# A change to a kernel

A Trainium2 kernel in raw Bass. Each change is traced through the code before it is run; then its result is given, and at the end why.

## The inputs

From the reference program:

~~~python
kernel_name = 'mk_xattn_ffn_d2_seqx_r4_fc6c06'
~~~

The reference program's inputs, by name, type and shape:

~~~text
x: float32 [128, 128, 256]
ctx_1024: float32 [128, 128, 256]
mask_1x1xSxS2_ik1: int32 [1, 1, 128, 128]
L0_xattn_w_q: float32 [256, 256]
L0_xattn_b_q: float32 [256]
L0_xattn_w_k: float32 [256, 256]
L0_xattn_b_k: float32 [256]
L0_xattn_w_v: float32 [256, 256]
L0_xattn_b_v: float32 [256]
L0_xattn_w_o: float32 [256, 256]
L0_xattn_b_o: float32 [256]
L0_ffn_Wg: float32 [256, 8]
L0_ffn_bg: float32 [8]
L0_ffn_W1: float32 [8, 256, 1024]
L0_ffn_b1: float32 [8, 1024]
L0_ffn_W2: float32 [8, 1024, 256]
L0_ffn_b2: float32 [8, 256]
L1_xattn_Wv: float32 [16, 16]
L1_xattn_Wk: float32 [16, 16]
L1_xattn_Wq: float32 [16, 16]
L1_xattn_Wo: float32 [256, 256]
L1_xattn_bo: float32 [256]
L1_ffn_W_fc: float32 [1024, 256]
L1_ffn_W_proj: float32 [256, 1024]
~~~

## The kernel

This version passes the check below. Parts that the changes do not touch are left out, as marked.

~~~python
from contextlib import ExitStack
import concourse.bass as bass
from concourse import mybir
F32 = mybir.dt.float32
F16 = mybir.dt.float16
BF16 = mybir.dt.bfloat16
I32 = mybir.dt.int32
U32 = mybir.dt.uint32
ALU = mybir.AluOpType
ACT = mybir.ActivationFunctionType
AX = mybir.AxisListType
P = 128
S = 128
D = 256
KB = D // P
HEADS = 16
DK = D // HEADS
PAIR = 2
QB = HEADS // 2
EXP = 8
HID = 1024
HB = HID // P
EPS = 1e-5
LN_X, CTX_X, W_X, QK_X, Y_X, H_X = 10, 6, 8, 6, 6, 6
PARTS = 3
CHUNKS = 4
CH = 4
LOOP = 4
def p2(e):
    return float(2.0 ** e)
class Unit:
    def __init__(self, base, off):
        self.base, self.off = base, off
# ... lines 34 to 40 left out
    def __init__(self, sem, per=1, count=None):
        self.sem, self.per, self.count = sem, per, count
    def wait(self, eng, unit, k=None):
# ... lines 44 to 83 left out
class Bank:
    def __init__(self, users, count):
        self.users, self.count = users, count
        self.at = {u[0]: i for i, u in enumerate(users)}
    def wait(self, eng, name, unit):
        n = self.at[name]
        step = unit.off + self.users[n][1]
        for m in range(n - 1, n - 1 - 8 * len(self.users), -1):
            _, lag, freed, k = self.users[m % len(self.users)]
# ... lines 93 to 97 left out
class Kit:
    def __init__(self, nc, ctx, stage, whole=None):
        self.nc, self.ctx, self.stage, self.whole, self.sems = nc, ctx, stage, whole or self, []
    def sb(self, name, shape, dt):
        return self.ctx.enter_context(self.nc.sbuf_tensor(f"{self.stage}_{name}", shape, dt))
    def ps(self, name):
        return self.ctx.enter_context(self.nc.psum_tensor(f"{self.stage}_{name}", [P, 512], F32))
    def sem(self, name):
        self.whole.sems.append(self.nc.alloc_semaphore(name=f"{self.stage}_{name}"))
        return self.whole.sems[-1]
    def end_phase(self):
        self.nc.clear_and_free_semaphores(self.sems)
        self.nc.all_engine_barrier()
    def sig(self, name, per=1, count=None):
        return Sig(self.sem(name), per, count)
    def dsig(self, name, n=1):
        return DmaSig([self.sem(f"{name}_a"), self.sem(f"{name}_b")], n)
def three_passes(eng, out, l_hi, l_lo, r_hi, r_lo, start, stop):
# ... lines 116 to 244 stand in the diff
        self.st = [k.sb(f"{name}_st{i}", [P, PAIR, 6], F32) for i in range(2)]
        self.mv = [k.sb(f"{name}_mv{i}", [P, PAIR, 2], F32) for i in range(2)]
        self.ve = [k.sb(f"{name}_ve{i}", [P, PAIR], F32) for i in range(2)]
        self.rs = [k.sb(f"{name}_rs{i}", [P, PAIR], F32) for i in range(2)]
        self.xn = [k.sb(f"{name}_xn{i}", [P, PAIR, D], F32) for i in range(2)]
# ... lines 250 to 271 left out
        g.tensor_tensor(self.rs[s][:, :], self.ve[s][:, :], self.c["minus_half"][:, :],
                        ALU.pow).then_inc(self.s_rs.sem, 1)
# ... lines 274 to 290 left out
def v4(t):
    return t.rearrange("p (b n) -> p b n", b=KB)
def attention(nc, k0, c, w, io, n_seq, first, glog_top=None, idx_d=None):
# ... lines 294 to 297 left out
    with ctx:
# ... lines 299 to 307 left out
        qS = four("qS", [P, QB, PAIR * S], F16)
        kS = four("kS", [P, QB, PAIR * S], F16)
        vx = four("vx", [P, PAIR, HEADS, 2 * DK], F32)
# ... lines 311 to 319 left out
        x1 = two("x1", [P, PAIR, D], F32)
        hT = two("hT", [P, 2, KB, PAIR * S], F16)
        gl = two("gl", [P, PAIR, EXP], F32)
        g8 = two("g8", [P, PAIR, EXP], F32)
        i8 = k.sb("i8", [P, EXP], U32)
        qkd = [nc.dram_tensor(f"qk_scratch{int(first)}{i}", (4, D, PAIR * S), F16, kind="Internal").ap() for i in range(2)]
        ring = [k.ps(f"ring{i}") for i in range(3)]
        sb_ = [k.ps(f"score{i}") for i in range(2)]
# ... lines 328 to 334 stand in the diff
        d_q, d_k, d_x1, d_h = k.dsig("d_q"), k.dsig("d_k"), k.dsig("d_x1"), k.dsig("d_h")
        d_stq, d_stk = k.dsig("d_stq", 6), k.dsig("d_stk", 6)
# ... lines 337 to 339 left out
        s_q, s_k, s_v, s_qh, s_ql, s_kh, s_kl, s_ve = (g(n) for n in "s_q s_k s_v s_qh s_ql s_kh s_kl s_vev".split())
        NC = PAIR * CHUNKS
# ... lines 342 to 356 left out
        with nc.Block() as block:
            @block.sync
            def _(sp):
# ... lines 360 to 391 left out
                def stack(u, done, dst, parts):
                    for hh in range(2):
                        for i, part in enumerate(parts):
                            src = part.rearrange("(b h d) n -> h d b n", h=2, d=DK)[hh]
                            at = 64 * hh + DK * i
                            done.inc(sp.dma_start(dst[u.slot4][at:at + DK, :, :], src), u)
                def stack_q(u):
                    d_q.wait(sp, u)
                    s_st.wait(sp, u.back(4))
                    hi, lo = qkd[u.slot][0], qkd[u.slot][1]
                    stack(u, d_stq, qS, (hi, hi, lo))
                def stack_k(u):
                    if first:
                        d_k.wait(sp, u)
                        hi, lo = qkd[u.slot][2], qkd[u.slot][3]
                    else:
                        hi, lo = io["ct"][u.no][0], io["ct"][u.no][1]
                    s_st.wait(sp, u.back(4))
                    stack(u, d_stk, kS, (hi, lo, hi))
                if first:
                    tasks = [(2, store_ct), (0, load), (6, store_x1), (2, store_q), (5, reload_x), (2, store_k),
                             (2, stack_q), (2, stack_k), (6, store_h)]
# ... lines 414 to 420 stand in the diff
                    d_x1.wait(sp, last)
# ... lines 422 to 424 left out
                if first:
                    sp.wait_ge(s_idx, 1)
                    sp.dma_start(idx_d, i8[0:n_seq, 0:2]).then_inc(s_idxd, 16)
                    sp.wait_ge(s_idxd, 16)
# ... lines 429 to 438 stand in the diff
                    s = u.slot
# ... lines 440 to 442 left out
                    part = [m3[s][:, :, 16 * i:16 * i + 16] for i in range(PARTS)]
# ... lines 444 to 468 left out
            def _(pe):
                pe.wait_ge(s_init, N0)
                ident = c["ident"][:, :]
# ... lines 472 to 512 left out
                    project(u, ring[2], lambda u: xT[u.slot], "wq", "bq", c["ones10"]).then_inc(s_q.sem, 1)
# ... lines 514 to 516 left out
                    project(u, ring[0], lambda u: cT[u.slot4], "wk", "bk", c["ones6"]).then_inc(s_k.sem, 1)
# ... lines 518 to 520 left out
                    project_rows(u, ring[2], lambda u: cT[u.slot4], "wv", "bv", c["ones6"]).then_inc(s_v.sem, 1)
# ... lines 522 to 600 left out
                    project_rows(u, ring[1], lambda u: yT[u.slot], "wo", "bo", c["ones6"]).then_inc(s_o.sem, 1)
# ... lines 602 to 628 left out
            def _(act):
# ... lines 630 to 651 left out
                def copy_v(u):
                    s_v.wait(act, u)
                    s_av.wait(act, u.back(4))
                    act.activation(vx[u.slot4][:, :, :, 0:DK],
                                   ring[2][:, :].rearrange("p (a h d) -> p a h d", a=PAIR, d=DK), ACT.Copy,
                                   scale=p2(-CTX_X - W_X)).then_inc(s_ve.sem, 1)
# ... lines 658 to 669 left out
                def copy_y(a):
                    def go(u):
                        s_av.wait(act, u, CHUNKS * (a + 1))
                        s_yt.wait(act, u.back(2), a + 1)
                        act.activation(yE[u.slot][:, a, :], avb[:, :], ACT.Copy).then_inc(s_ye.sem, 1)
                    return go
                def copy_gate(u):
                    s_g.wait(act, u)
                    s_g8.wait(act, u.back(2))
                    act.activation(gl[u.slot][:, :, :], ring[1][:, 0:PAIR * EXP].rearrange("p (a n) -> p a n", a=PAIR),
                                   ACT.Copy, scale=p2(-LN_X - W_X)).then_inc(s_gl.sem, 1)
# ... lines 681 to 684 left out
                for part in range(NC):
                    n = (part + T_FIRST) % NC
                    tasks += [(lag_t(n), expo(n))] + items[part]
# ... lines 688 to 694 stand in the diff
                        for f, ago in freed:
                            f.wait(v, u.back(ago))
                        v.scalar_tensor_tensor(out=slot_of(dst, u)[:, w0 + 1, :, :], in0=v4(src), scalar=scale,
                                               in1=slot_of(dst, u)[:, w0, :, :], op0=ALU.mult,
                                               op1=ALU.subtract).then_inc(done.sem, 1)
                    return go
                lo_x = lo_part(s_xl, ring[1][:, :], xT, 0, s_xh, [(s_q, 2)], 1.0)
                lo_c = lo_part(s_cl, ring[2][:, :], cT, 0, s_ch, [(s_v, 4), (d_ct, 4)], p2(CTX_X))
# ... lines 703 to 748 left out
                def top(u):
# ... lines 750 to 762 left out
                for part in range(NC):
# ... lines 764 to 840 stand in the diff
                                                           skip_runtime_bounds_check_because="VectorE has clamped them")
    return dict(enumerate(values, first))
def experts(nc, k0, c, w, io, n_seq, gate):
    units = n_seq // PAIR
    NC = PAIR * 2 * 2
    with ExitStack() as ctx:
        k = Kit(nc, ctx, f"{k0.stage}_loop", k0.whole)
        two = lambda name, shape, dt: [k.sb(f"{name}{i}", shape, dt) for i in range(2)]
# ... lines 849 to 859 left out
        s_m1, s_ge, s_hi, s_lo, s_m2 = (k.sig(f"m_{n}", NC) for n in "m1 ge hi lo m2".split())
        s_t, s_x2 = k.sig("m_t", 3 * PAIR), k.sig("m_x2", PAIR)
        x1v = io["x1"].rearrange("(u a) s d -> u s a d", a=PAIR)
        x2v = io["x2"].rearrange("(u a) s d -> u s a d", a=PAIR)
        with nc.Block() as block:
            @block.sync
            def _(sp):
                def load(u):
                    s_m1.wait(sp, u.back(2))
                    d_h.inc(sp.dma_start(hT[u.slot][:, :, :, :], io["h"][u.no]), u)
                    s_t.wait(sp, u.back(2))
                    d_x.inc(sp.dma_start(x1[u.slot][:, :, :], x1v[u.no]), u)
                def store(u):
                    s_x2.wait(sp, u)
                    d_o.inc(sp.dma_start(x2v[u.no], x2[u.slot][:, :, :]), u)
                run_steps(sp, [(0, load), (3, store)], units, 3)
                for s in range(2):
                    d_o.wait(sp, Unit(0, units - 2 + s))
# ... lines 878 to 929 left out
            def _(act):
                e_now = {}
                def read(u):
                    e_now.update(read_experts(nc, act, w["idx"], u, 0))
                def gelu(n):
                    a, ex, half = n // 4, n // 2 % 2, n % 2
                    def go(u):
                        s_m1.wait(act, u, n + 1)
                        s_lo.wait(act, u, n + 1 - NH)
                        e = e_now[2 * a + ex]
                        for j in range(4):
                            i = act.activation(hf[n % NH][:, j, :], hb_[n % 4][:, j * S:(j + 1) * S], ACT.Gelu,
                                               bias=w["b1"][:, bass.ds(e * HB + (4 * half + j), 1)],
                                               scale=p2(-LN_X - W_X))
                        i.then_inc(s_ge.sem, 1)
                    return go
                run_steps(act, [(1, read)] + [(1, gelu(n)) for n in range(NC)], units, 3)
            @block.vector
            def _(v):
                def split(n):
# ... lines 950 to 959 left out
                def add(a):
                    def go(u):
# ... lines 962 to 965 left out
                        at = x1[u.slot][:, a, :]
                        for i in range(4):
                            ex, part = i // 2, i % 2
                            to, done = (sums[i][:, a, :], s_t) if i < 3 else (x2[u.slot][:, a, :], s_x2)
                            v.scalar_tensor_tensor(out=to, in0=yb[a][ex][:, part * D:(part + 1) * D],
                                                   scalar=gate[:, bass.ds(u.no * PAIR + a, 1), ex], in1=at,
                                                   op0=ALU.mult, op1=ALU.add).then_inc(done.sem, 1)
                            if i < 3:
                                s_t.wait(v, u, 3 * a + i + 1)
                            at = to
                    return go
                tasks = []
                for n in range(NC):
                    tasks.append((1, split(n)))
                    if n == 2:
                        tasks.append((2, add(1)))
# ... lines 982 to 1056 stand in the diff
    NC = HB // 2
    STEPS, BETA = 5, 0.9
    with ExitStack() as ctx:
        k = Kit(nc, ctx, f"{k0.stage}_loop", k0.whole)
        two = lambda name, shape, dt: [k.sb(f"{name}{i}", shape, dt) for i in range(2)]
        hT = two("sp_h", [P, 2, KB, PAIR * S], F16)
        x3 = two("sp_x3", [P, PAIR, D], F32)
# ... lines 1064 to 1073 left out
        s_m1, s_r, s_q, s_hi, s_lo, s_m2 = (k.sig(f"p_{n}", NC) for n in "m1 r q hi lo m2".split())
# ... lines 1075 to 1078 left out
        with nc.Block() as block:
            @block.sync
            def _(sp):
                def load(u):
                    s_m1.wait(sp, u.back(2))
                    d_h.inc(sp.dma_start(hT[u.slot][:, :, :, :], io["h3"][u.no]), u)
                    s_out.wait(sp, u.back(2))
                    d_x.inc(sp.dma_start(x3[u.slot][:, :, :], x3v[u.no]), u)
                def store(u):
                    s_out.wait(sp, u)
                    d_o.inc(sp.dma_start(outv[u.no], out[u.slot][:, :, :]), u)
                run_steps(sp, [(0, load), (3, store)], units, 3)
                for s in range(2):
                    d_o.wait(sp, Unit(0, units - 2 + s))
# ... lines 1093 to 1130 left out
            def _(act):
                def relu(n):
                    def go(u):
                        s_m1.wait(act, u, n + 1)
                        s_q.wait(act, u.back(1), n + 1)
                        act.activation(r[n][:, :, :], v4(hb_[n][:, :]), ACT.Relu, scale=p2(-LN_X - W_X)).then_inc(s_r.sem, 1)
                    return go
                def square(n):
                    def go(u):
                        s_r.wait(act, u, n + 1)
                        s_m2.wait(act, u.back(1), n + 1)
                        act.activation(fh[n][:, :, :], r[n][:, :, :], ACT.Square, scale=p2(F_X // 2)).then_inc(s_hi.sem, 1)
                    return go
                def copy_y(u):
                    s_m2.wait(act, u)
                    s_out.wait(act, u.back(2))
                    act.activation(y[u.slot][:, :, :], yb[u.slot][:, :].rearrange("p (a n) -> p a n", a=PAIR), ACT.Copy,
                                   scale=p2(-F_X - W_X)).then_inc(s_y.sem, 1)
                tasks = []
                for n in range(NC):
                    tasks += [(1, relu(n)), (1, square(n))]
                    if n == 1:
                        tasks.append((2, copy_y))
                run_steps(act, tasks, units, 3)
            @block.gpsimd
            def _(g):
                def sq(n):
                    def go(u):
                        s_r.wait(g, u, n + 1)
                        s_lo.wait(g, u.back(1), n + 1)
                        g.tensor_tensor(q[n][:, :, :], r[n][:, :, :], r[n][:, :, :], ALU.mult).then_inc(s_q.sem, 1)
                    return go
                run_steps(g, [(1, sq(n)) for n in range(NC)], units, 3)
            @block.vector
            def _(v):
# ... lines 1166 to 1172 left out
                def fire(first_step, last_step):
                    def go(u):
# ... lines 1175 to 1179 left out
                        for n in range(max(first_step, 2), last_step + 1):
                            m = yy if n == 2 else mem[:, :, :]
                            at = 1 + 3 * (n - 2)
                            s_sp.wait(v, u, at)
                            v.scalar_tensor_tensor(out=pot[:, :, :], in0=m, scalar=BETA, in1=yy, op0=ALU.mult,
                                                   op1=ALU.add).then_inc(s_sp.sem, 1)
                            s_sp.wait(v, u, at + 1)
                            v.scalar_tensor_tensor(out=mem[:, :, :], in0=m, scalar=1.0, in1=pot[:, :, :], op0=ALU.is_gt,
                                                   op1=ALU.subtract, reverse1=True).then_inc(s_sp.sem, 1)
                            s_sp.wait(v, u, at + 2)
                            v.scalar_tensor_tensor(out=cnt[:, :, :], in0=mem[:, :, :], scalar=1.0, in1=cnt[:, :, :],
                                                   op0=ALU.is_gt, op1=ALU.add).then_inc(s_sp.sem, 1)
                        if last_step == STEPS:
# ... lines 1193 to 1195 left out
                            v.scalar_tensor_tensor(out=out[u.slot][:, :, :], in0=cnt[:, :, :], scalar=1.0 / STEPS,
                                                   in1=x3[u.slot][:, :, :], op0=ALU.mult, op1=ALU.add).then_inc(s_out.sem, 1)
                    return go
                run_steps(v, [(1, low(0)), (2, fire(1, 2)), (1, low(1)), (2, fire(3, 3)), (1, low(2)), (2, fire(4, 4)),
                              (1, low(3)), (2, fire(5, 5))], units, 3)
# ... lines 1201 to 1207 stand in the diff
            io[name] = nc.dram_tensor(f"{name}_scratch", (n_seq // PAIR, P, 2, KB, PAIR * S), F16, kind="Internal").ap()
        io["ct"] = nc.dram_tensor("ct_scratch", (n_seq // PAIR, 2, D, PAIR * S), F16, kind="Internal").ap()
# ... lines 1210 to 1242 stand in the diff
    from concourse.bass_utils import run_bass_kernel_spmd as _run
    nc = _bacc.Bacc("TRN2", target_bir_lowering=False, num_devices=1)
    arrays, io = {}, {}
    short = {"ctx_1024": "ctx", "mask_1x1xSxS2_ik1": "mask"}
    for name, value in inputs.items():
        a = _np.ascontiguousarray(value)
        if name in _ROWS:
# ... lines 1250 to 1252 left out
        io[key] = nc.dram_tensor(f"in_{key}", a.shape, mybir.dt.from_np(a.dtype), kind="ExternalInput").ap()
    n_seq = io["x"].shape[0]
    io["out"] = nc.dram_tensor("out_x", tuple(io["x"].shape), F32, kind="ExternalOutput").ap()
# ... lines 1256 to 1258 left out
~~~

## The check

Each version is built for the chip and then run in the instruction-level simulator with its race detector on. The run must end, and the outputs must be finite and agree with the reference within bounds. A version can fail by a data race, a semaphore race, a deadlock, NaN or inf, wrong values, a read of memory that it has not written, or a refusal by the build. The simulator fills memory that was never written with NaN and refuses most reads of bytes that still belong to an earlier tile.

## Change 1, to the kernel above

~~~diff
--- before.py
+++ after.py
@@ -116,129 +116,118 @@
     eng.matmul(out, l_hi, r_hi, start=start, stop=False)
     eng.matmul(out, l_hi, r_lo, start=False, stop=False)
     return eng.matmul(out, l_lo, r_hi, start=False, stop=stop)
-def constants(nc, k, io):
-    c = {}
-    c["ident"] = k.sb("ident", [P, P], F32)
-    c["identb"] = k.sb("identb", [P, P], BF16)
+def together(nc, *programs):
+    with nc.Block() as block:
+        for name in ("sync", "tensor", "scalar", "vector", "gpsimd"):
+            def run(eng, parts=[p[name] for p in programs if name in p]):
+                for part in parts:
+                    part(eng)
+            {"sync": block.sync, "tensor": block.tensor, "scalar": block.scalar, "vector": block.vector,
+             "gpsimd": block.gpsimd}[name](run)
+def constants(k):
+    c = {"ident": k.sb("ident", [P, P], F32), "identb": k.sb("identb", [P, P], BF16)}
+    sel1 = k.sb("sel1", [P, HEADS, 1], BF16)
     c["sel"] = k.sb("sel", [P, HEADS, P], BF16)
     c["ones10"] = k.sb("ones10", [2, D], F16)
     c["ones6"] = k.sb("ones6", [2, D], F16)
     c["minus_half"] = k.sb("minus_half", [P, PAIR], F32)
-    s = k.sem("s_const")
-    with nc.Block() as block:
-        @block.gpsimd
-        def _(g):
-            g.memset(c["ident"][:, :], 0.0).then_inc(s, 1)
-            g.memset(c["identb"][:, :], 0.0).then_inc(s, 1)
-            g.memset(c["sel"][:, :, :], 0.0).then_inc(s, 1)
-            g.memset(c["ones10"][:, :], p2(LN_X)).then_inc(s, 1)
-            g.memset(c["ones6"][:, :], p2(CTX_X)).then_inc(s, 1)
-            g.memset(c["minus_half"][:, :], -0.5).then_inc(s, 1)
-            g.wait_ge(s, 6)
-            n = 6
-            for m in ("ident", "identb"):
-                g.affine_select(out=c[m][:, :], in_=c[m][:, :], compare_op=ALU.not_equal, fill=1.0,
-                                base=0, pattern=[[-1, P]], channel_multiplier=1).then_inc(s, 1)
+    s, s_sel = k.sem("s_const"), k.sem("s_sel")
+    zeroed = [c["ident"][:, :], c["identb"][:, :], sel1[:, :, :]]
+    c["s_ident"], c["ident_ready"] = s, len(zeroed) + 1
+    def gpsimd(g):
+        for t in zeroed:
+            g.memset(t, 0.0).then_inc(s, 1)
+        g.wait_ge(s, len(zeroed))
+        for m in ("ident", "identb"):
+            g.affine_select(out=c[m][:, :], in_=c[m][:, :], compare_op=ALU.not_equal, fill=1.0, base=0,
+                            pattern=[[-1, P]], channel_multiplier=1).then_inc(s, 1)
+        n = 0
+        for g0 in (0, 64):
+            for part in range(PARTS):
+                g.affine_select(out=sel1[:, :, 0], in_=sel1[:, :, 0], compare_op=ALU.not_equal, fill=1.0,
+                                base=-(g0 + 16 * part), pattern=[[-1, HEADS]], channel_multiplier=1).then_inc(s_sel, 1)
                 n += 1
-            for g0 in (0, 64):
-                for part in range(PARTS):
-                    g.affine_select(out=c["sel"][:, :, :], in_=c["sel"][:, :, :],
-                                    compare_op=ALU.not_equal, fill=1.0, base=-(g0 + 16 * part),
-                                    pattern=[[-1, HEADS], [0, P]], channel_multiplier=1).then_inc(s, 1)
-                    n += 1
-                    g.wait_ge(s, n)
-    return c
-def prepare_weights(nc, k, c, mats, rows):
+                g.wait_ge(s_sel, n)
+        g.memset(c["ones10"][:, :], p2(LN_X))
+        g.memset(c["ones6"][:, :], p2(CTX_X))
+        g.memset(c["minus_half"][:, :], -0.5)
+    def vector(v):
+        v.wait_ge(s_sel, 2 * PARTS)
+        v.tensor_copy(c["sel"][:, :, :], sel1[:, :, :].to_broadcast([P, HEADS, P]))
+    return c, {"gpsimd": gpsimd}, {"vector": vector}
+def weight_buffers(k, mats, rows):
     out = {}
-    jobs = []
     for name, w, tr in mats:
-        n_out, n_in = (w.shape[0], w.shape[1]) if tr else (w.shape[1], w.shape[0])
-        hi = k.sb(f"{name}_hi", [P, n_in // P, n_out], F16)
-        lo = k.sb(f"{name}_lo", [P, n_in // P, n_out], F16)
-        out[name] = (hi, lo)
+        n_out, n_in = w.shape if tr else w.shape[::-1]
+        out[name] = tuple(k.sb(f"{name}_{x}", [P, n_in // P, n_out], F16) for x in ("hi", "lo"))
     for name, b in rows:
-        out[name] = k.sb(f"{name}_rows", [2, b.shape[-1]], F16)
-    with ExitStack() as tmp:
-        kk = Kit(nc, tmp, f"{k.stage}_tmp", k.whole)
-        bank = [kk.ps(f"prep_ps{i}") for i in range(2)]
-        work = []
-        loads = []
-        for name, w, tr in mats:
-            hi, lo = out[name]
-            r, cc = w.shape
-            raw = kk.sb(f"{name}_raw", [P, r // P, cc], F32) if r >= P else None
-            loads.append((raw, w))
-            if tr:
-                for ib in range(cc // P):
-                    for ob in range(0, r // P, 4):
-                        nb = min(4, r // P - ob)
-                        work.append(("t", raw, ib, ob, nb, hi[:, ib, ob * P:(ob + nb) * P],
-                                     lo[:, ib, ob * P:(ob + nb) * P], len(loads)))
-            else:
-                for ib in range(r // P):
-                    work.append(("c", raw, ib, 0, 0, hi[:, ib, :], lo[:, ib, :], len(loads)))
-        rrow = {}
+        out[name] = k.sb(f"{name}_rows", [2, b.shape[0] * b.shape[1]], F16)
+    return out
+def prepare_weights(kk, c, out, mats, rows):
+    loads, turned, plain, biases, parts_of = [], [], [], [], {}
+    bank = [kk.ps(f"prep_ps{i}") for i in range(2)]
+    for name, w, tr in mats:
+        r, n = w.shape
+        hi, lo = out[name]
+        raw = kk.sb(f"{name}_raw", [P, r // P, n], F32)
+        loads.append((raw[:, :, :], w.rearrange("(b p) n -> p b n", p=P)))
+        if tr:
+            for ib in range(n // P):
+                for ob in range(0, r // P, 4):
+                    nb = min(4, r // P - ob)
+                    at = slice(ob * P, (ob + nb) * P)
+                    turned.append(([raw[:, ob + j, ib * P:(ib + 1) * P] for j in range(nb)], hi[:, ib, at],
+                                   lo[:, ib, at], len(loads)))
+        else:
+            plain.append((raw[:, :, :], hi[:, :, :], lo[:, :, :], len(loads)))
+    for name, b in rows:
+        r, n = b.shape
+        raw, parts = kk.sb(f"{name}_rawrow", [r, n], F32), kk.sb(f"{name}_parts", [r, 2, n], F16)
+        loads.append((raw[:, :], b))
+        biases.append((raw[:, :], parts[:, 0, :], parts[:, 1, :], len(loads)))
+        parts_of[name] = parts
+    s_ld, s_t, s_hi, s_lo, s_row = (kk.sem(f"prep_{x}") for x in ("ld", "t", "hi", "lo", "row"))
+    def jobs():
+        for n, (blocks, hi, lo, ld) in enumerate(turned):
+            yield bank[n % 2][:, 0:len(blocks) * P], hi, lo, ld, n + 1
+        for src, hi, lo, ld in plain + biases:
+            yield src, hi, lo, ld, 0
+    count = len(turned) + len(plain) + len(biases)
+    def sync(sp):
+        for to, src in loads:
+            sp.dma_start(to, src).then_inc(s_ld, 16)
+    def place_rows(g):
+        g.wait_ge(s_lo, count)
+        moves = 0
         for name, b in rows:
-            n = b.shape[-1]
-            raw = kk.sb(f"{name}_rawrow", [1, n], F32)
-            parts = kk.sb(f"{name}_parts", [1, 2, n], F16)
-            rrow[name] = (raw, parts, out[name])
-            loads.append((raw, b))
-        s_ld, s_t, s_hi, s_lo, s_row = (kk.sem(f"prep_{x}") for x in ("ld", "t", "hi", "lo", "row"))
-        tw = [w for w in work if w[0] == "t"]
-        with nc.Block() as block:
-            @block.sync
-            def _(sp):
-                for raw, w in loads:
-                    if raw.shape[0] == 1:
-                        sp.dma_start(raw[:, :], w).then_inc(s_ld, 16)
-                    else:
-                        sp.dma_start(raw[:, :, :], w.rearrange("(b p) n -> p b n", p=P)).then_inc(s_ld, 16)
-                sp.wait_ge(s_lo, len(work) + len(rows))
-                for name, b in rows:
-                    raw, parts, dst = rrow[name]
-                    for i in range(2):
-                        sp.dma_start(dst[i:i + 1, :], parts[:, i, :]).then_inc(s_row, 16)
-                sp.wait_ge(s_row, 32 * len(rows))
-            @block.tensor
-            def _(pe):
-                pe.wait_ge(s_ld, 16 * len(loads))
-                for n, (_, raw, ib, ob, nb, hi, lo, _l) in enumerate(tw):
-                    if n >= 2:
-                        pe.wait_ge(s_lo, n - 1)
-                    for j in range(nb):
-                        m = pe.transpose(bank[n % 2][:, j * P:(j + 1) * P],
-                                         raw[:, ob + j, ib * P:(ib + 1) * P], c["ident"][:, :])
-                    m.then_inc(s_t, 1)
-            ordered = tw + [w for w in work if w[0] == "c"]
-            @block.scalar
-            def _(act):
-                act.wait_ge(s_ld, 16 * len(loads))
-                for n, (kind, raw, ib, ob, nb, hi, lo, _l) in enumerate(ordered):
-                    if kind == "t":
-                        act.wait_ge(s_t, n + 1)
-                        src = bank[n % 2][:, 0:nb * P]
-                    else:
-                        src = raw[:, ib, :]
-                    act.activation(hi, src, ACT.Copy, scale=p2(W_X)).then_inc(s_hi, 1)
-                for name, b in rows:
-                    raw, parts, dst = rrow[name]
-                    act.activation(parts[:, 0, :], raw[:, :], ACT.Copy, scale=p2(W_X)).then_inc(s_hi, 1)
-            @block.vector
-            def _(v):
-                v.wait_ge(s_ld, 16 * len(loads))
-                for n, (kind, raw, ib, ob, nb, hi, lo, _l) in enumerate(ordered):
-                    v.wait_ge(s_hi, n + 1)
-                    src = bank[n % 2][:, 0:nb * P] if kind == "t" else raw[:, ib, :]
-                    v.scalar_tensor_tensor(out=lo, in0=src, scalar=p2(W_X), in1=hi, op0=ALU.mult,
-                                           op1=ALU.subtract).then_inc(s_lo, 1)
-                for n, (name, b) in enumerate(rows):
-                    raw, parts, dst = rrow[name]
-                    v.wait_ge(s_hi, len(ordered) + n + 1)
-                    v.scalar_tensor_tensor(out=parts[:, 1, :], in0=raw[:, :], scalar=p2(W_X),
-                                           in1=parts[:, 0, :], op0=ALU.mult,
-                                           op1=ALU.subtract).then_inc(s_lo, 1)
-    return out
+            r, n = b.shape
+            for i in range(2):
+                for j in range(r):
+                    g.dma_start(out[name][i:i + 1, j * n:(j + 1) * n], parts_of[name][j:j + 1, i, :]).then_inc(s_row, 16)
+                    moves += 1
+        g.wait_ge(s_row, 16 * moves)
+    def tensor(pe):
+        pe.wait_ge(c["s_ident"], c["ident_ready"])
+        for n, (blocks, hi, lo, ld) in enumerate(turned):
+            pe.wait_ge(s_ld, 16 * len(loads))
+            if n >= 2:
+                pe.wait_ge(s_lo, n - 1)
+            for j, x in enumerate(blocks):
+                m = pe.transpose(bank[n % 2][:, j * P:(j + 1) * P], x, c["ident"][:, :])
+            m.then_inc(s_t, 1)
+    def scalar(act):
+        act.wait_ge(s_ld, 16 * len(loads))
+        for src, hi, lo, ld, t in jobs():
+            if t:
+                act.wait_ge(s_t, t)
+            act.activation(hi, src, ACT.Copy, scale=p2(W_X)).then_inc(s_hi, 1)
+    def vector(v):
+        v.wait_ge(s_ld, 16 * len(loads))
+        for n, (src, hi, lo, ld, t) in enumerate(jobs()):
+            v.wait_ge(s_hi, n + 1)
+            v.scalar_tensor_tensor(out=lo, in0=src, scalar=p2(W_X), in1=hi, op0=ALU.mult,
+                                   op1=ALU.subtract).then_inc(s_lo, 1)
+    return {"sync": sync, "tensor": tensor, "scalar": scalar, "vector": vector}, {"gpsimd": place_rows}
 class Norm:
     def __init__(self, k, name, c, ticks_v, ticks_g):
         self.c, self.ticks_v, self.ticks_g = c, ticks_v, ticks_g
@@ -328,7 +317,7 @@
         tb = [k.ps(f"scoreT{i}") for i in range(2)]
         avb = k.ps("av")
         tag = "a" if first else "b"
-        s_init, N0 = k.sem("s_init"), 14
+        s_init, N0 = k.sem("s_init"), 6
         ticks_v, ticks_g, ticks_s = (k.sem(f"ticks_{e}") for e in "vgs")
         ln0, ln1 = (Norm(k, f"{n}{tag}", c, ticks_v, ticks_g) for n in ("ln0", "ln1"))
         d_x, d_c, d_xr = k.dsig("d_x"), k.dsig("d_c"), k.dsig("d_xr")
@@ -414,7 +403,6 @@
                 else:
                     tasks = [(2, stack_k), (0, load), (6, store_x1), (2, store_q), (5, reload_x), (2, stack_q),
                              (6, store_h)]
-                sp.wait_ge(s_init, N0)
                 run_steps(sp, tasks, units, DEPTH)
                 for s in range(2):
                     last = Unit(0, units - 2 + s)
@@ -429,10 +417,6 @@
             @block.gpsimd
             def _(p):
                 for t in m3:
-                    p.memset(t[:, :, :], 0.0).then_inc(s_init, 1)
-                for t in vx:
-                    p.memset(t[:, :, :, :], 1.0).then_inc(s_init, 1)
-                for t in qS + kS:
                     p.memset(t[:, :, :], 0.0).then_inc(s_init, 1)
                 p.wait_ge(s_init, N0)
                 def maxima(u):
@@ -688,7 +672,8 @@
                 run_steps(act, tasks, units, DEPTH)
             @block.vector
             def _(v):
-                v.wait_ge(s_init, N0)
+                for t in vx:
+                    v.memset(t[:, :, :, DK:2 * DK], 1.0).then_inc(s_init, 1)
                 def lo_part(done, src, dst, w0, after, freed, scale):
                     def go(u):
                         after.wait(v, u)
@@ -764,77 +749,69 @@
                     tasks += items[part] + [(3, row_max(part))]
                 tasks += [(6, top)] * first
                 run_steps(v, tasks, units, DEPTH)
-def gates(nc, k, top, gate, n_seq):
-    with ExitStack() as tmp:
-        kk = Kit(nc, tmp, f"{k.stage}_tmp", k.whole)
-        e = kk.sb("gate_e", [P, n_seq], F32)
-        d = kk.sb("gate_d", [P, n_seq], F32)
-        s = kk.sem("s_gate")
-        with nc.Block() as block:
-            @block.vector
-            def _(v):
-                v.tensor_tensor(d[:, :], top[:, :, 1], top[:, :, 0], ALU.subtract).then_inc(s, 1)
-                v.wait_ge(s, 2)
-                v.tensor_scalar(d[:, :], e[:, :], 1.0, None, ALU.add).then_inc(s, 1)
-                v.wait_ge(s, 3)
-                v.reciprocal(d[:, :], d[:, :]).then_inc(s, 1)
-                v.wait_ge(s, 4)
-                v.tensor_scalar(gate[:, :, 0], d[:, :], p2(-H_X - W_X), None, ALU.mult).then_inc(s, 1)
-                v.wait_ge(s, 5)
-                v.tensor_tensor(gate[:, :, 1], gate[:, :, 0], e[:, :], ALU.mult).then_inc(s, 1)
-            @block.scalar
-            def _(act):
-                act.wait_ge(s, 1)
-                act.activation(e[:, :], d[:, :], ACT.Exp).then_inc(s, 1)
-def prepare_experts(nc, k, c, io, idx_d, n_seq):
-    w = {"w1_hi": k.sb("w1_hi", [P, EXP, KB, HID], F16), "w1_lo": k.sb("w1_lo", [P, EXP, KB, HID], F16),
-         "w2": k.sb("w2", [P, EXP, HB, 2, D], F16),
-         "b1": k.sb("b1T", [P, EXP * HB], F32), "idx": k.sb("idx", [1, 2 * n_seq], U32)}
+def gates(kk, top, gate, n_seq):
+    e, d = kk.sb("gate_e", [P, n_seq], F32), kk.sb("gate_d", [P, n_seq], F32)
+    s = kk.sem("s_gate")
+    def vector(v):
+        v.tensor_tensor(d[:, :], top[:, :, 1], top[:, :, 0], ALU.subtract).then_inc(s, 1)
+        v.wait_ge(s, 2)
+        v.tensor_scalar(d[:, :], e[:, :], 1.0, None, ALU.add).then_inc(s, 1)
+        v.wait_ge(s, 3)
+        v.reciprocal(d[:, :], d[:, :]).then_inc(s, 1)
+        v.wait_ge(s, 4)
+        v.tensor_scalar(gate[:, :, 0], d[:, :], p2(-H_X - W_X), None, ALU.mult).then_inc(s, 1)
+        v.wait_ge(s, 5)
+        v.tensor_tensor(gate[:, :, 1], gate[:, :, 0], e[:, :], ALU.mult)
+    def scalar(act):
+        act.wait_ge(s, 1)
+        act.activation(e[:, :], d[:, :], ACT.Exp).then_inc(s, 1)
+    return {"vector": vector, "scalar": scalar}
+def expert_buffers(k, n_seq):
+    return {"w1_hi": k.sb("w1_hi", [P, EXP, KB, HID], F16), "w1_lo": k.sb("w1_lo", [P, EXP, KB, HID], F16),
+            "w2": k.sb("w2", [P, EXP, HB, 2, D], F16),
+            "b1": k.sb("b1T", [P, EXP * HB], F32), "idx": k.sb("idx", [1, 2 * n_seq], U32)}
+def prepare_experts(kk, c, w, io, idx_d):
+    SLOTS, HALVES = 4, 2
     jobs = []
     for e in range(EXP):
-        jobs.append((io["L0_ffn_W1"][e].rearrange("(b p) n -> p b n", p=P), "w1", e))
-        jobs.append((io["L0_ffn_W2"][e].rearrange("(b p) n -> p b n", p=P), "w2", e))
-    N = len(jobs)
-    with ExitStack() as tmp:
-        kk = Kit(nc, tmp, f"{k.stage}_expert", k.whole)
-        raw = [kk.sb(f"expert_raw{i}", [P, KB * HID], F32) for i in range(3)]
-        b1r = kk.sb("b1_raw", [EXP * HB, P], F32)
-        bank = kk.ps("b1_ps")
-        s_ld = [kk.sem(f"expert_ld{i}") for i in range(3)]
-        s_hi, s_lo, s_b, s_t, s_i = (kk.sem(f"expert_{x}") for x in ("hi", "lo", "b", "t", "i"))
-        def part(name, e, i):
-            return w["w2"][:, e, :, i, :] if name == "w2" else w["w1_lo" if i else "w1_hi"][:, e, :, :]
-        def view(i, name):
-            return raw[i % 3][:, :].rearrange("p (b n) -> p b n", b=KB if name == "w1" else HB)
-        with nc.Block() as block:
-            @block.sync
-            def _(sp):
-                sp.dma_start(b1r[:, :], io["L0_ffn_b1"].rearrange("e (b p) -> (e b) p", p=P)).then_inc(s_b, 16)
-                sp.dma_start(w["idx"][:, :], idx_d.rearrange("(o t) n -> o (t n)", o=1)).then_inc(s_i, 16)
-                for i, (src, name, e) in enumerate(jobs):
-                    if i >= 3:
-                        sp.wait_ge(s_lo, i - 2)
-                    sp.dma_start(view(i, name), src).then_inc(s_ld[i % 3], 16)
-            @block.tensor
-            def _(pe):
-                pe.wait_ge(s_b, 16)
-                pe.transpose(bank[:, 0:EXP * HB], b1r[:, :], c["ident"][0:EXP * HB, 0:EXP * HB]).then_inc(s_t, 1)
-            @block.scalar
-            def _(act):
-                for i, (src, name, e) in enumerate(jobs):
-                    act.wait_ge(s_ld[i % 3], 16 * (i // 3 + 1))
-                    act.activation(part(name, e, 0), view(i, name), ACT.Copy, scale=p2(W_X)).then_inc(s_hi, 1)
-            @block.vector
-            def _(v):
-                v.wait_ge(s_t, 1)
-                v.tensor_copy(w["b1"][:, :], bank[:, 0:EXP * HB])
-                v.wait_ge(s_i, 16)
-                v.tensor_scalar(w["idx"][:, :], w["idx"][:, :], EXP - 1, None, ALU.min)
-                for i, (src, name, e) in enumerate(jobs):
-                    v.wait_ge(s_hi, i + 1)
-                    v.scalar_tensor_tensor(out=part(name, e, 1), in0=view(i, name), scalar=p2(W_X),
-                                           in1=part(name, e, 0), op0=ALU.mult, op1=ALU.subtract).then_inc(s_lo, 1)
-    return w
+        for i in range(HALVES):
+            at = slice(i * KB // HALVES, (i + 1) * KB // HALVES)
+            jobs.append((io["L0_ffn_W1"][e].rearrange("(b p) n -> p b n", p=P)[:, at, :],
+                         w["w1_hi"][:, e, at, :], w["w1_lo"][:, e, at, :]))
+            at = slice(i * HB // HALVES, (i + 1) * HB // HALVES)
+            jobs.append((io["L0_ffn_W2"][e].rearrange("(b p) n -> p b n", p=P)[:, at, :],
+                         w["w2"][:, e, at, 0, :], w["w2"][:, e, at, 1, :]))
+    raw = [kk.sb(f"expert_raw{i}", [P, KB * HID // HALVES], F32) for i in range(SLOTS)]
+    b1r = kk.sb("b1_raw", [EXP * HB, P], F32)
+    bank = kk.ps("b1_ps")
+    s_ld = [kk.sem(f"expert_ld{i}") for i in range(SLOTS)]
+    s_hi, s_lo, s_b, s_t, s_i = (kk.sem(f"expert_{x}") for x in ("hi", "lo", "b", "t", "i"))
+    def view(i):
+        return raw[i % SLOTS][:, :].rearrange("p (b n) -> p b n", b=jobs[i][1].shape[1])
+    def sync(sp):
+        sp.dma_start(b1r[:, :], io["L0_ffn_b1"].rearrange("e (b p) -> (e b) p", p=P)).then_inc(s_b, 16)
+        sp.dma_start(w["idx"][:, :], idx_d.rearrange("(o t) n -> o (t n)", o=1)).then_inc(s_i, 16)
+        for i, (src, hi, lo) in enumerate(jobs):
+            if i >= SLOTS:
+                sp.wait_ge(s_lo, i - SLOTS + 1)
+            sp.dma_start(view(i), src).then_inc(s_ld[i % SLOTS], 16)
+    def tensor(pe):
+        pe.wait_ge(s_b, 16)
+        pe.transpose(bank[:, 0:EXP * HB], b1r[:, :], c["ident"][0:EXP * HB, 0:EXP * HB]).then_inc(s_t, 1)
+    def scalar(act):
+        for i, (src, hi, lo) in enumerate(jobs):
+            act.wait_ge(s_ld[i % SLOTS], 16 * (i // SLOTS + 1))
+            act.activation(hi, view(i), ACT.Copy, scale=p2(W_X)).then_inc(s_hi, 1)
+    def vector(v):
+        v.wait_ge(s_t, 1)
+        v.tensor_copy(w["b1"][:, :], bank[:, 0:EXP * HB])
+        v.wait_ge(s_i, 16)
+        v.tensor_scalar(w["idx"][:, :], w["idx"][:, :], EXP - 1, None, ALU.min)
+        for i, (src, hi, lo) in enumerate(jobs):
+            v.wait_ge(s_hi, i + 1)
+            v.scalar_tensor_tensor(out=lo, in0=view(i), scalar=p2(W_X), in1=hi, op0=ALU.mult,
+                                   op1=ALU.subtract).then_inc(s_lo, 1)
+    return {"sync": sync, "tensor": tensor, "scalar": scalar, "vector": vector}
 def read_experts(nc, eng, idx, u, first):
     at = idx[0:1, bass.ds(u.no * (2 * PAIR) + first, 2 * PAIR - first)]
     _, values = nc.values_load_multi_w_load_instructions(at, engines=[eng.engine], min_val=0, max_val=EXP - 1,
@@ -982,75 +959,66 @@
                     if n == NC - 1:
                         tasks.append((1, add(0)))
                 run_steps(v, tasks, units, 3)
-def prepare_shared_heads(nc, k, c, io, w):
-    for name, n in (("wa", P), ("wo", D)):
-        nb = 1 if name == "wa" else KB
-        w[name] = (k.sb(f"{name}2_hi", [P, nb, n], F16), k.sb(f"{name}2_lo", [P, nb, n], F16))
-    w["mask"] = k.sb("mask4", [P, CH * S], BF16)
-    w["maskT"] = k.sb("maskT4", [P, CH * S], BF16)
+def shared_head_buffers(k):
+    return {"wa": (k.sb("wa_hi", [P, 1, P], F16), k.sb("wa_lo", [P, 1, P], F16)),
+            "wo": (k.sb("wo2_hi", [P, KB, D], F16), k.sb("wo2_lo", [P, KB, D], F16)),
+            "mask": k.sb("mask4", [P, CH * S], BF16), "maskT": k.sb("maskT4", [P, CH * S], BF16)}
+def prepare_shared_heads(kk, c, w, io):
     masked = -1e20 * p2(2 * QK_X)
-    with ExitStack() as tmp:
-        kk = Kit(nc, tmp, f"{k.stage}_shared", k.whole)
-        bd = [kk.sb(f"bd{i}", [P, P], F32) for i in range(3)]
-        wo = kk.sb("wo_raw2", [P, KB, D], F32)
-        woT = kk.sb("woT2", [P, KB, D], F32)
-        mi = kk.sb("mask_int", [P, S], I32)
-        mf = kk.sb("mask_f", [P, S], F32)
-        b1, b2, b3, b4 = (kk.ps(f"sh_ps{i}") for i in range(4))
-        s_z, s_ld, s_mk, s_pe, s_v, s_a = (kk.sem(f"sh_{x}") for x in ("z", "ld", "mk", "pe", "v", "a"))
-        with nc.Block() as block:
-            @block.gpsimd
-            def _(g):
-                for t in bd:
-                    g.memset(t[:, :], 0.0).then_inc(s_z, 1)
-            @block.sync
-            def _(sp):
-                sp.dma_start(mi[:, :], io["mask"].rearrange("a b s n -> (a b s) n")).then_inc(s_mk, 16)
-                sp.wait_ge(s_z, 3)
-                for t, name in zip(bd, ("Wq", "Wk", "Wv")):
-                    for h in range(P // DK):
-                        at = slice(h * DK, (h + 1) * DK)
-                        sp.dma_start(t[at, at], io[f"L1_xattn_{name}"]).then_inc(s_ld, 16)
-                sp.dma_start(wo[:, :, :], io["L1_xattn_Wo"].rearrange("(b p) n -> p b n", p=P)).then_inc(s_ld, 16)
-            @block.tensor
-            def _(pe):
-                pe.wait_ge(s_ld, 16 * (3 * (P // DK) + 1))
-                pe.matmul(b1[:, 0:P], bd[0][:, :], bd[1][:, :], start=True, stop=True).then_inc(s_pe, 1)
-                for ib in range(KB):
-                    for ob in range(KB):
-                        m = pe.transpose(b2[:, ib * D + ob * P:ib * D + (ob + 1) * P], wo[:, ob, ib * P:(ib + 1) * P],
-                                         c["ident"][:, :])
-                m.then_inc(s_pe, 1)
-                pe.wait_ge(s_v, 1)
-                for ib in range(KB):
-                    m = pe.matmul(b3[:, ib * D:(ib + 1) * D], bd[2][:, :], woT[:, ib, :], start=True, stop=True)
-                m.then_inc(s_pe, 1)
-                pe.wait_ge(s_v, 6)
-                pe.transpose(b4[:, 0:S // 2].bitcast(BF16), w["mask"][:, 0:S], c["identb"][:, :]).then_inc(s_pe, 1)
-            @block.scalar
-            def _(act):
-                act.wait_ge(s_pe, 1)
-                act.activation(w["wa"][0][:, 0, :], b1[:, 0:P], ACT.Copy, scale=p2(W_X)).then_inc(s_a, 1)
-                act.wait_ge(s_pe, 3)
-                act.activation(w["wo"][0][:, :, :], v4(b3[:, :]), ACT.Copy, scale=p2(W_X)).then_inc(s_a, 1)
-            @block.vector
-            def _(v):
-                v.wait_ge(s_pe, 2)
-                v.tensor_copy(woT[:, :, :], v4(b2[:, :])).then_inc(s_v, 1)
-                v.wait_ge(s_mk, 16)
-                v.tensor_scalar(mf[:, :], mi[:, :], 0.0, masked, ALU.is_equal, ALU.mult).then_inc(s_v, 1)
-                v.wait_ge(s_v, 2)
-                for j in range(CH):
-                    v.tensor_copy(w["mask"][:, j * S:(j + 1) * S], mf[:, :]).then_inc(s_v, 1)
-                v.wait_ge(s_a, 1)
-                v.scalar_tensor_tensor(out=w["wa"][1][:, 0, :], in0=b1[:, 0:P], scalar=p2(W_X), in1=w["wa"][0][:, 0, :],
-                                       op0=ALU.mult, op1=ALU.subtract)
-                v.wait_ge(s_a, 2)
-                v.scalar_tensor_tensor(out=w["wo"][1][:, :, :], in0=v4(b3[:, :]), scalar=p2(W_X),
-                                       in1=w["wo"][0][:, :, :], op0=ALU.mult, op1=ALU.subtract)
-                v.wait_ge(s_pe, 4)
-                for j in range(CH):
-                    v.tensor_copy(w["maskT"][:, j * S:(j + 1) * S], b4[:, 0:S // 2].bitcast(BF16))
+    bd = [kk.sb(f"bd{i}", [P, P], F32) for i in range(3)]
+    wo = kk.sb("wo_raw2", [P, KB, D], F32)
+    woT = kk.sb("woT2", [P, KB, D], F32)
+    mi = kk.sb("mask_int", [P, S], I32)
+    mf = kk.sb("mask_f", [P, S], F32)
+    b1, b2, b3, b4 = (kk.ps(f"sh_ps{i}") for i in range(4))
+    s_z, s_ld, s_mk, s_pe, s_v, s_a = (kk.sem(f"sh_{x}") for x in ("z", "ld", "mk", "pe", "v", "a"))
+    def gpsimd(g):
+        for t in bd:
+            g.memset(t[:, :], 0.0).then_inc(s_z, 1)
+        g.dma_start(mi[:, :], io["mask"].rearrange("a b s n -> (a b s) n")).then_inc(s_mk, 16)
+        g.dma_start(wo[:, :, :], io["L1_xattn_Wo"].rearrange("(b p) n -> p b n", p=P)).then_inc(s_ld, 16)
+        g.wait_ge(s_z, 3)
+        for t, name in zip(bd, ("Wq", "Wk", "Wv")):
+            for h in range(P // DK):
+                at = slice(h * DK, (h + 1) * DK)
+                g.dma_start(t[at, at], io[f"L1_xattn_{name}"]).then_inc(s_ld, 16)
+    def tensor(pe):
+        pe.wait_ge(s_ld, 16 * (3 * (P // DK) + 1))
+        pe.matmul(b1[:, 0:P], bd[0][:, :], bd[1][:, :], start=True, stop=True).then_inc(s_pe, 1)
+        for ib in range(KB):
+            for ob in range(KB):
+                m = pe.transpose(b2[:, ib * D + ob * P:ib * D + (ob + 1) * P], wo[:, ob, ib * P:(ib + 1) * P],
+                                 c["ident"][:, :])
+        m.then_inc(s_pe, 1)
+        pe.wait_ge(s_v, 1)
+        for ib in range(KB):
+            m = pe.matmul(b3[:, ib * D:(ib + 1) * D], bd[2][:, :], woT[:, ib, :], start=True, stop=True)
+        m.then_inc(s_pe, 1)
+        pe.wait_ge(s_v, 6)
+        pe.transpose(b4[:, 0:S // 2].bitcast(BF16), w["mask"][:, 0:S], c["identb"][:, :]).then_inc(s_pe, 1)
+    def scalar(act):
+        act.wait_ge(s_pe, 1)
+        act.activation(w["wa"][0][:, 0, :], b1[:, 0:P], ACT.Copy, scale=p2(W_X)).then_inc(s_a, 1)
+        act.wait_ge(s_pe, 3)
+        act.activation(w["wo"][0][:, :, :], v4(b3[:, :]), ACT.Copy, scale=p2(W_X)).then_inc(s_a, 1)
+    def vector(v):
+        v.wait_ge(s_pe, 2)
+        v.tensor_copy(woT[:, :, :], v4(b2[:, :])).then_inc(s_v, 1)
+        v.wait_ge(s_mk, 16)
+        v.tensor_scalar(mf[:, :], mi[:, :], 0.0, masked, ALU.is_equal, ALU.mult).then_inc(s_v, 1)
+        v.wait_ge(s_v, 2)
+        for j in range(CH):
+            v.tensor_copy(w["mask"][:, j * S:(j + 1) * S], mf[:, :]).then_inc(s_v, 1)
+        v.wait_ge(s_a, 1)
+        v.scalar_tensor_tensor(out=w["wa"][1][:, 0, :], in0=b1[:, 0:P], scalar=p2(W_X), in1=w["wa"][0][:, 0, :],
+                               op0=ALU.mult, op1=ALU.subtract)
+        v.wait_ge(s_a, 2)
+        v.scalar_tensor_tensor(out=w["wo"][1][:, :, :], in0=v4(b3[:, :]), scalar=p2(W_X),
+                               in1=w["wo"][0][:, :, :], op0=ALU.mult, op1=ALU.subtract)
+        v.wait_ge(s_pe, 4)
+        for j in range(CH):
+            v.tensor_copy(w["maskT"][:, j * S:(j + 1) * S], b4[:, 0:S // 2].bitcast(BF16))
+    return {"tensor": tensor, "scalar": scalar, "vector": vector, "gpsimd": gpsimd}
 F_X = 4
 def spiking(nc, k0, c, w, io, n_seq):
     units = n_seq // PAIR
@@ -1201,7 +1169,6 @@
 def build(nc, io, n_seq=128):
     with ExitStack() as ctx:
         k = Kit(nc, ctx, "all")
-        c = constants(nc, k, io)
         for name in ("x1", "x2", "x3"):
             io[name] = nc.dram_tensor(f"{name}_scratch", (n_seq, S, D), F32, kind="Internal").ap()
         for name in ("h", "h3"):
@@ -1210,33 +1177,42 @@
         idx_d = nc.dram_tensor("idx_scratch", (n_seq, 2), U32, kind="Internal").ap()
         top = k.sb("top", [P, n_seq, 2], F32)
         gate = k.sb("gate", [P, n_seq, 2], F32)
+        c, make_constants, make_selectors = constants(k)
+        late_mats = [("wf", io["L1_ffn_W_fc"], True), ("wp", io["L1_ffn_W_proj"], True)]
+        late_rows = [("bo", io["L1_xattn_bo"]), ("b2", io["L0_ffn_b2"])]
+        w_late = weight_buffers(k, late_mats, late_rows)
+        w_late.update(shared_head_buffers(k))
         with ExitStack() as c1:
             k1 = Kit(nc, c1, "phase1")
-            w = prepare_weights(nc, k1, c, [("wq", io["L0_xattn_w_q"], True), ("wk", io["L0_xattn_w_k"], True),
-                                            ("wv", io["L0_xattn_w_v"], True), ("wo", io["L0_xattn_w_o"], True),
-                                            ("wg", io["L0_ffn_Wg"], False)],
-                                [("bq", io["L0_xattn_b_q"]), ("bk", io["L0_xattn_b_k"]), ("bv", io["L0_xattn_b_v"]),
-                                 ("bo", io["L0_xattn_b_o"]), ("bg", io["L0_ffn_bg"])])
+            mats = [("wq", io["L0_xattn_w_q"], True), ("wk", io["L0_xattn_w_k"], True), ("wv", io["L0_xattn_w_v"], True),
+                    ("wo", io["L0_xattn_w_o"], True), ("wg", io["L0_ffn_Wg"], False)]
+            biases = [("bq", io["L0_xattn_b_q"]), ("bk", io["L0_xattn_b_k"]), ("bv", io["L0_xattn_b_v"]),
+                      ("bo", io["L0_xattn_b_o"]), ("bg", io["L0_ffn_bg"])]
+            w = weight_buffers(k1, mats, biases)
+            with ExitStack() as tmp:
+                together(nc, make_constants, *prepare_weights(Kit(nc, tmp, "prep1", k1), c, w, mats, biases),
+                         make_selectors)
             attention(nc, k1, c, w, io, n_seq, True, top, idx_d)
             k1.end_phase()
-        gates(nc, k, top, gate, n_seq)
         with ExitStack() as c2:
             k2 = Kit(nc, c2, "phase2")
-            w = prepare_weights(nc, k2, c, [], [("b2", io["L0_ffn_b2"])])
-            w.update(prepare_experts(nc, k2, c, io, idx_d, n_seq))
+            w = expert_buffers(k2, n_seq)
+            w["b2"] = w_late["b2"]
+            with ExitStack() as tmp:
+                kk = Kit(nc, tmp, "prep2", k2)
+                split, rows = prepare_weights(kk, c, w_late, late_mats, late_rows)
+                together(nc, gates(kk, top, gate, n_seq), split, prepare_shared_heads(kk, c, w_late, io),
+                         prepare_experts(kk, c, w, io, idx_d), rows)
             experts(nc, k2, c, w, io, n_seq, gate)
             k2.end_phase()
         with ExitStack() as c3:
             k3 = Kit(nc, c3, "phase3")
-            w = prepare_weights(nc, k3, c, [], [("bo", io["L1_xattn_bo"])])
-            prepare_shared_heads(nc, k3, c, io, w)
-            attention(nc, k3, c, w, io, n_seq, False)
+            attention(nc, k3, c, w_late, io, n_seq, False)
             k3.end_phase()
         with ExitStack() as c4:
             k4 = Kit(nc, c4, "phase4")
-            w = prepare_weights(nc, k4, c, [("wf", io["L1_ffn_W_fc"], True), ("wp", io["L1_ffn_W_proj"], True)], [])
-            spiking(nc, k4, c, w, io, n_seq)
-_ROWS = ("L0_xattn_b_q", "L0_xattn_b_k", "L0_xattn_b_v", "L0_xattn_b_o", "L0_ffn_bg", "L1_xattn_bo", "L0_ffn_b2")
+            spiking(nc, k4, c, w_late, io, n_seq)
+_ROWS = ("L0_xattn_b_q", "L0_xattn_b_k", "L0_xattn_b_v", "L0_xattn_b_o", "L0_ffn_bg", "L1_xattn_bo")
 def kernel(**inputs):
     import numpy as _np
     import concourse.bacc as _bacc
~~~

### Trace

1. The hunks, in order.
   - `together` is new. `constants` now returns programs, with `sel1`, `s_const` and `s_sel`.
   - `prepare_weights` is split into buffers and per-engine programs: banks `prep_ps0/1`, semaphores `prep_*`.
   - In `attention`, `N0` goes from 14 to 6. The sync and vector waits on `s_init` go, the `qS`/`kS` memsets go, and the `vx` memset moves to vector and covers half.
   - `gates`, `prepare_experts` (4 raw slots, half jobs) and `prepare_shared_heads` (its DMAs now on gpsimd) become programs.
   - `build` makes late weights resident. `L0_ffn_b2` leaves `_ROWS`.

2. Constants. Three memsets bring `s` to 3, and `g.wait_ge(s, 3)` covers all three tiles. The affine_selects give 4 (ident) and 5 (identb). `ident_ready` is 3+1=4. Could identb's increment supply the 4? Both are on one queue, and the Trainium skill's PSUM page calls the GpSimd queue strict FIFO. Its GPSIMD page warns that cores are not synchronised between instructions, but completion joins all eight, and identb starts on each core after ident's share. So 4 means ident is written.

3. `sel1`: six in-place selects, each followed by `g.wait_ge(s_sel, n)` for n=1..6. Vector waits for 6, then broadcasts [128,16,1] to [128,16,128]. The condition p-h-(g0+16·part) is the old one without its zero-step dimension, so the ones fall on the same rows. `ones10`, `ones6` and `minus_half` lose their increments; their readers are in later blocks, after this block ends. The old code also handed `b1` and `maskT` on with no increment across that same boundary, so these writes rest on the block end.

4. Preparation in phase 1. Five matrices and five rows make 10 loads; every consumer waits for 160, the full total. Each 256×256 transposed matrix gives two jobs (ib=0,1, nb=2), so 8 turned jobs, plus 1 plain and 5 biases: `count`=14. Job 0 uses bank 0 and job 1 bank 1. Job 2 waits `s_lo`>=1, so job 0's split is done, and that followed scalar's read through `s_hi`>=1. Job 7 waits for 6, which frees job 5's bank. `jobs()` runs turned, plain, biases for both engines, so `s_hi`>=n+1 matches, ending at 14. `place_rows` waits `s_lo`>=14, makes 10 moves and waits 160. Nothing dangles.

5. Row shapes. `b2` is now [8,256]: raw on 8 partitions, parts [8,2,256]. Row j goes to columns j·256 of [2,2048], the flattening the [1,2048] form gave. Moves in phase 2 are 2+16=18, waited at 288. Source and destination are both F16, so GpSimd needs no cast.

6. `s_init`. The old count 14 is `m3` 2, `vx` 4, `qS` 4, `kS` 4. The new one is 2 from gpsimd and 4 from vector, total 6, so `pe.wait_ge(s_init, N0)` needs every increment. Does gpsimd's wait for 6 deadlock? Vector issues its memsets before any wait, so no. Ones go to columns 16..31 of each `vx` head, and `copy_v` writes 0..15: the bytes are disjoint and together cover the head. PE waits for both `s_init` and scalar's work.

7. Does removing the `qS`/`kS` zeros expose unwritten rows? `stack` writes `64 * hh + DK * i` for i=0..2: rows 0..47 and 64..111. Rows 48..63 and 112..127 are never written now. A score matmul over 48 rows per half does not touch them; one over 64 would read unwritten rows. The score matmul lines are left out, so the width is not shown. This stays the main uncertainty and is not counted as a fault.

8. Were the dropped waits needed otherwise? Sync's guarded its DMA writes against those memsets, now gone; slot reuse is still held by `s_st.wait(sp, u.back(4))`. Vector starts without seeing `m3` zeroed. The printed `m3` uses are gpsimd's `part`, behind gpsimd's own wait; other vector lines are left out.

9. Phase 2 queue order is gates, split, shared, experts, rows.
   - Gates: vector increments to 1, scalar's exp gives 2, vector goes on to 5.
   - Split: 4 loads, waited at 64. `wf` [1024,256] gives 2·2=4 turned jobs and `wp` [256,1024] gives 8 with nb=2; with two rows, count=14.
   - PE's `s_const`>=4 still holds, because `s_const` belongs to kit `all` and `k1.end_phase` clears only `k1`'s list.
   - Shared: `s_ld` takes 24+1 DMAs = 400, matching 16·25. gpsimd waits `s_z`>=3 before filling diagonals. `s_v` reaches 1+1+4=6, and `s_pe` and `s_a` follow 1,2,3,4 and 1,2.
   
   gpsimd's shared part waits on no later part. `rows` needs only split's `s_lo`. Every wait points to an earlier or concurrent part, so no cycle forms.

10. Expert jobs: 8·4=32. Job 0 is `W1` [128,1,1024], job 1 `W2` [128,4,256], both 4096 bytes in a slot. Job 4 waits `s_lo`>=1 (job 0 done), job 17 waits 14 (job 13 done), job 31 waits 28 (job 27 done). Scalar waits `s_ld[i%4]` at 16·(i//4+1): 16, then 80 for i=17, then 128. Only one DMA per slot semaphore is in flight. Both halves of KB and HB are covered.

11. PSUM in phase 2's preparation: 2+4+1=7 banks of 8, each its own tile.

12. SBUF peak in phase 2, bytes per partition, n_seq=128.
   - Constants 5928, `top`+`gate` 2048: 7976.
   - Late: `wf` 8192, `wp` 8192, rows 512+4096, `wa` 512, `wo` 2048, masks 2048: 25600.
   - Experts: 131072+256+1024=132352. Sum 165928.
   - Temporary: raws 16384, rows 4096, gates 1024, shared 6656, experts 16896: 45056.
   
   The total is 210984 against about 208 KiB, the usable figure of the Trainium skill's SBUF page. It fits with about 1,800 bytes left, enough for small padding. Phase 1 grows by about 25 KiB; its total cannot be formed from the printed lines.

13. Names and lifetimes. Phase 3 takes `bo`, `wa`, `wo`, `mask`, `maskT` from `w_late`, phase 4 takes `wf`, `wp`, and phase 2 takes `b2`; all are written in the phase 2 block. Kit `all` outlives them, so no temporary can cover them. `bitcast(BF16)` still gives 64 words = 128 columns. The Bass name prefixes `all_`, `phase1_`, `prep1_`, `prep2_` keep names distinct.

14. Weighing. No printed count, slot or wait fails. The riskiest new access is the reading of `qS`/`kS` without zeros, closed only as far as `stack` fills the 48 rows that carry data. Next are the space margin of about 1,800 bytes and phase 1's unseen total. The forecast is a pass, with NaN or a read of unwritten rows, then a space refusal, as the ways it could miss.

Verdict before the run: it passes the check (chance of passing: 77 in 100).

### Result

The version passed the check.

## Why change 1 passed

A near version deadlocked:

~~~text
DeadlockException: Deadlock detected!
simulate(): machine quiescent with 29 timeline(s) still parked — deadlock:
  core 0 I-124: parked on SemWait { wait: SyncWait { sync_type: semaphore, id: 104, ant_name: Some("prep1_prep_hi"), wait_mode: sem_ge_imm, wait_value: Some(1), wait_reg: None }, receive_overhead_ns: 7 }
[cut]
~~~

From that version to this one:

~~~diff
--- before.py
+++ after.py
@@ -155,5 +155,5 @@
         v.wait_ge(s_sel, 2 * PARTS)
         v.tensor_copy(c["sel"][:, :, :], sel1[:, :, :].to_broadcast([P, HEADS, P]))
-    return c, {"gpsimd": gpsimd, "vector": vector}
+    return c, {"gpsimd": gpsimd}, {"vector": vector}
 def weight_buffers(k, mats, rows):
     out = {}
@@ -1178,5 +1178,5 @@
         top = k.sb("top", [P, n_seq, 2], F32)
         gate = k.sb("gate", [P, n_seq, 2], F32)
-        c, make_constants = constants(k)
+        c, make_constants, make_selectors = constants(k)
         late_mats = [("wf", io["L1_ffn_W_fc"], True), ("wp", io["L1_ffn_W_proj"], True)]
         late_rows = [("bo", io["L1_xattn_bo"]), ("b2", io["L0_ffn_b2"])]
@@ -1191,5 +1191,6 @@
             w = weight_buffers(k1, mats, biases)
             with ExitStack() as tmp:
-                together(nc, *prepare_weights(Kit(nc, tmp, "prep1", k1), c, w, mats, biases), make_constants)
+                together(nc, make_constants, *prepare_weights(Kit(nc, tmp, "prep1", k1), c, w, mats, biases),
+                         make_selectors)
             attention(nc, k1, c, w, io, n_seq, True, top, idx_d)
             k1.end_phase()
~~~

The change puts several programs on one in-order queue per engine, so a wait in an early part holds back every later part on that engine. The code decides the case: `together` runs `for part in parts: part(eng)` in argument order.

The weakest place is gpsimd in phase 1. It carries `make_constants` and `place_rows`, and the latter opens with `g.wait_ge(s_lo, count)`, count 14. The tensor queue opens with `pe.wait_ge(c["s_ident"], c["ident_ready"])`, value 4, which only the constants' gpsimd program can supply.

In the near version `make_constants` came last. gpsimd then waits for `s_lo`, vector needs `s_hi`, scalar needs `s_t`, the transposes need `s_const`, and its increments stand behind gpsimd's wait. The message shows one link, `prep1_prep_hi` waiting for 1. Since the first job is a turned one, scalar stops before its first increment; the rest of the ring is read from code.

Here `together(nc, make_constants, *prepare_weights(` issues the memsets and selects first. Their only waits are on gpsimd's own increments, so `s_const` reaches 4 and the chain runs. `make_selectors` last keeps vector's wait for `s_sel` behind the splits; with constants first, that wait alone would close no ring.

Phase 2 keeps the same rule: `rows` is the last argument, after the shared part that issues DMAs on gpsimd.

On a chip. No chip run of this version is shown, and a pass in the simulator leaves that open.

The trace in hindsight. The forecast was right. Step 9 uses the deciding rule, queue order against waits, but only for phase 2. For phase 1, steps 2 and 4 count `s_const` to 4 and `s_lo` to 14 without asking which program stands first on gpsimd, and that is where the near version hung. "Nothing dangles" is true but does not give that reason.

The recount agrees: 14 jobs and 160 in phase 1, 288 and 400 in phase 2, 210984 bytes.

Step 7 rested on left-out score lines, step 8 on left-out vector lines, step 12 on an unseen phase 1 total. The pass settles that both phases fit, and in the simulator that unwritten `qS`/`kS` rows did no harm.

To carry over. When programs are merged into one block by concatenating their per-engine parts, write out each engine's order in every such block and check that no early part waits on something that needs a later part of the same queue.
